# Input sparsification and LSTM layers around a gated cumulative-scan layer

A Trainium2 kernel in raw Bass, and a series of changes to it. Each change is traced through the code, then its result is given.

The kernel sparsifies the input, then runs LSTM layers and a gated layer built on cumulative scans. In `lstm`, 128 rounds of 8 time steps process the hidden units as two halves, `first` and `second`. PE adds bias, input and recurrent products into each half's PSUM banks; DVE transposes them through `GT` and adds their two parts into the `PRE` banks; ACT applies Tanh and Sigmoid, and DVE forms the new cell values, and the new hidden values as high and low fp16 parts in `H`. Pool scales the inputs of coming steps by `SXB` and adds `HH` back to the layer's input. Hand-overs between engines, and most dependent pairs on one engine, are ordered by semaphores, which PE, ACT and DVE compare mostly with the step number `now`.

## The inputs

The reference program's inputs, by name, type and shape:

~~~text
x: float32 [4, 1024, 512]
cond_1024: float32 [4, 512]
L1_cond_Wx: float32 [512, 2048]
L1_cond_Wh: float32 [512, 2048]
L1_cond_b: float32 [2048]
L2_cond_W_f: float32 [512, 512]
L2_cond_b_f: float32 [512]
L2_cond_W_i: float32 [512, 512]
L2_cond_b_i: float32 [512]
L2_cond_W_h: float32 [512, 512]
L2_cond_b_h: float32 [512]
L3_cond_Wx: float32 [512, 2048]
L3_cond_Wh: float32 [512, 2048]
L3_cond_b: float32 [2048]
~~~

## The kernel

This version passes the check below. Parts that the changes do not touch are left out, as marked.

~~~python
import concourse.bass as bass
from concourse import mybir
from contextlib import ExitStack
F32 = mybir.dt.float32
F16 = mybir.dt.float16
BF16 = mybir.dt.bfloat16
I32 = mybir.dt.int32
ALU = mybir.AluOpType
ACT = mybir.ActivationFunctionType
AX = mybir.AxisListType
B, T, D = 4, 1024, 512
P = 128
NC = D // P
Q = 32
NJ = P // Q
G4 = 4 * D
NG = 4 * NC
TB = T // P
U = 8
UB = U * B
ROUNDS = T // U
XCOLS = T * B
V = 4
VB = V * B
BETWEEN = 3
SUMS = NC * B
PREP = 6
XTAIL = 2 * UB
NF = NC // 2
RUNS = ((0, 3, 1), (0, 0, 3), (NF, 3, 1), (NF, 0, 3))
GA = NG // 2
USUAL = (2.0 ** -6, 1.0)
H_SCALE = 2.0 ** 7
W_TOP = 2.0 ** 13
BIG = 3.0e38
class Sems:
    def __init__(self, nc, ctx, prefix, names):
        self.h = {n: ctx.enter_context(nc.semaphore(prefix + n)) for n in names.split()}
    def __getitem__(self, n):
        return self.h[n]
def in_chip_order():
    at = 0
    for chunk, gate, n in RUNS:
        yield at, slice(gate, gate + n), slice(chunk, chunk + NF)
        at += n * NF
def load_weight(dst, src, sp, sem, chunks=range(NC)):
    v = src.rearrange("(k p) (g m) -> p k g m", p=P, g=4)
    for k in chunks:
        for at, gates, units in in_chip_order():
            n = (gates.stop - gates.start) * NF
            sp.dma_start(dst[:, k, at * P:(at + n) * P].rearrange("p (g m) -> p g m", m=NF * P),
                         v[:, k, gates, units.start * P:units.stop * P]).then_inc(sem, 16)
def load_and_sparsify(nc, m, x, cond, lstm_loads):
    with ExitStack() as ctx:
        s = Sems(nc, ctx, "a_", "x0 x1 cond weights id0 tp cpv cps one absd recs recl expd thd zs cum le "
                                "hot gat gate2 msk upd recp")
        tp = [ctx.enter_context(nc.psum_tensor(f"tp{i}", [P, 512], F32)) for i in range(8)]
        PART = 4
# ... lines 59 to 61 left out
        gm = ctx.enter_context(nc.sbuf_tensor("gm", [P, 2, T], F32))
        mk = ctx.enter_context(nc.sbuf_tensor("mk", [P, 2, T + 1], F32))
# ... lines 64 to 66 left out
        def col(k, n):
            return sm[:, k * n_tiles + n:k * n_tiles + n + 1]
        def xt(n):
            b, c = divmod(n, NC)
            return m.xa[:, c, 0:XCOLS].rearrange("p (t b) -> p b t", b=B)[:, b, :]
# ... lines 72 to 86 left out
        @block.gpsimd
        def _(pool):
            nc.gpsimd.memset(m.ident[:], 0.0).then_inc(s["id0"], 1)
            pool.wait_ge(s["id0"], 1)
            nc.gpsimd.affine_select(out=m.ident[:], in_=m.ident[:], compare_op=ALU.not_equal, fill=1.0,
                                    base=0, pattern=[[-1, P]], channel_multiplier=1).then_inc(s["id0"], 1)
            nc.gpsimd.memset(m.eps[:], 1e-8)
            nc.gpsimd.memset(m.xa_all[:, NC * XCOLS:], 0.0).then_inc(s["one"], 1)
            for i in range(2, n_tiles + 3):
                if i - 2 < n_tiles:
                    n = i - 2
                    pool.wait_ge(s["le"], n + 1)
                    if n >= 2:
                        pool.wait_ge(s["gat"], n - 1)
                    nc.gpsimd.tensor_tensor(dd[n % 2], mk[:, n % 2, 0:T], mk[:, n % 2, 1:T + 1], ALU.subtract).then_inc(s["hot"], 1)
                if i >= 3:
                    n = i - 3
                    pool.wait_ge(s["msk"], n + 1)
                    nc.gpsimd.tensor_tensor(xt(n), xt(n), gm[:, n % 2, :], ALU.mult).then_inc(s["upd"], 1)
        @block.tensor
        def _(pe):
            pe.wait_ge(s["id0"], 2)
            for n in range(B * TB):
                if n % PART == 0:
                    k = n // PART
                    pe.wait_ge(s[f"x{k % 2}"], 16 * (k // 2 + 1))
                if n >= 8:
                    pe.wait_ge(s["cpv"] if n % 2 == 0 else s["cps"], (n - 8) // 2 + 1)
                for c in range(NC):
                    last = nc.tensor.transpose(tp[n % 8][:, c * P:(c + 1) * P], ring[:, n % (2 * PART), c * P:(c + 1) * P], m.ident[:])
                last.then_inc(s["tp"], 1)
        def out_of(n):
            b, tb = divmod(n, TB)
            dst = m.xa[:, :, 0:XCOLS].rearrange("p c (t b) -> p c b t", b=B)[:, :, b, tb * P:(tb + 1) * P]
            return dst, tp[n % 8][:].rearrange("p (c t) -> p c t", c=NC)
        @block.scalar
        def _(act):
            def absolute(n):
                if n % NC == 0:
                    act.wait_ge(s["cpv"], (n // NC + 1) * TB // 2)
                    act.wait_ge(s["cps"], (n // NC + 1) * TB // 2)
                if n >= 4:
                    act.wait_ge(s["msk"], n - 3)
                nc.scalar.activation(ax[n % 4], xt(n), ACT.Abs, accum_out=col(0, n)).then_inc(s["absd"], 1)
            def exponential(n):
                act.wait_ge(s["recs"], n + 1)
                if n >= 2:
                    act.wait_ge(s["le"], n - 1)
                nc.scalar.activation(pi[n % 2], ax[n % 4], ACT.Exp, scale=col(2, n), accum_out=col(3, n)).then_inc(s["expd"], 1)
            def thresholds(n):
                act.wait_ge(s["recp"], n + 1)
                nc.scalar.activation(pi[n % 2], pi[n % 2], ACT.Copy, scale=col(4, n)).then_inc(s["thd"], 1)
            for i in range(n_tiles + 2):
                b, c = divmod(i, NC)
# ... lines 141 to 152 left out
        def _(dve):
# ... lines 154 to 157 left out
            def reciprocal(n):
                dve.wait_ge(s["absd"], n + 1)
                nc.vector.reciprocal(col(1, n), col(0, n)).then_inc(s["recl"], 1)
                dve.wait_ge(s["recl"], n + 1)
                nc.vector.tensor_scalar(col(2, n), col(1, n), 2.0, None, ALU.mult).then_inc(s["recs"], 1)
            def reciprocal_pi(n):
                dve.wait_ge(s["expd"], n + 1)
                nc.vector.reciprocal(col(4, n), col(3, n)).then_inc(s["recp"], 1)
            def cumulate(n):
                b, c = divmod(n, NC)
                dve.wait_ge(s["thd"], n + 1)
                nc.vector.tensor_tensor_scan(pi[n % 2], running, pi[n % 2], 0.0, ALU.mult, ALU.add).then_inc(s["cum"], 1)
                dve.wait_ge(s["cum"], n + 1)
                if n >= 2:
                    dve.wait_ge(s["hot"], n - 1)
                nc.vector.tensor_scalar(mk[:, n % 2, 1:T + 1], pi[n % 2], 0.001, m.cond[:, c, b:b + 1], ALU.add, ALU.is_le).then_inc(s["le"], 1)
            def mask(n):
                dve.wait_ge(s["hot"], n + 1)
                nc.vector.tensor_tensor_reduce(out=dd[n % 2], in0=dd[n % 2], in1=ax[n % 4], scale=1.0, scalar=0.0, op0=ALU.mult,
                                               op1=ALU.add, accum_out=col(5, n)).then_inc(s["gat"], 1)
                dve.wait_ge(s["gat"], n + 1)
                nc.vector.scalar_tensor_tensor(col(6, n), mk[:, n % 2, T:T + 1], BIG, col(5, n), ALU.mult, ALU.add).then_inc(s["gate2"], 1)
                dve.wait_ge(s["gate2"], n + 1)
                if n >= 2:
                    dve.wait_ge(s["upd"], n - 1)
                nc.vector.tensor_scalar(gm[:, n % 2, :], ax[n % 4], col(6, n), 1.0, ALU.is_ge, ALU.add).then_inc(s["msk"], 1)
            dve.wait_ge(s["cond"], 16 * NC)
            for i in range(n_tiles + 3):
                b, c = divmod(i, NC)
                if c == 0 and b < B:
                    for n in range(b * TB, (b + 1) * TB, 2):
                        dve.wait_ge(s["tp"], n + 1)
                        dst, src = out_of(n)
                        nc.vector.tensor_copy(dst, src).then_inc(s["cpv"], 1)
                if i < n_tiles:
                    reciprocal(i)
                if 2 <= i < n_tiles + 2:
                    cumulate(i - 2)
                if 1 <= i <= n_tiles:
                    reciprocal_pi(i - 1)
                if i >= 3:
                    mask(i - 3)
def lstm(nc, m, tag, x_all, weights, wh, b, wh_there, also_load=()):
    with ExitStack() as ctx:
        s = Sems(nc, ctx, tag, "bias biasd biasp exponent usual sxb xh xscaled xhi xw sq vmax root prep zero br0 ones amaxk amax amaxall cond dbl hi lo next "
                               "gates_a tr_a to_a pre_a preo_a g_a pr_a c_a tc_a hi_a h_a "
                               "gates_b tr_b to_b pre_b preo_b g_b pr_b c_b tc_b hi_b h_b xadd "
                               + " ".join(f"wh{k}" for k in range(wh_there, NC)))
        sbt = lambda n, shape, dt=F32: ctx.enter_context(nc.sbuf_tensor(tag + n, shape, dt))
        pst = lambda n: ctx.enter_context(nc.psum_tensor(tag + n, [P, 512], F32))
        M = NF * B
        H = sbt("H", [P, V, NC, Q], F16)
        HH = sbt("HH", [P, 2, V, NC * B])
        XC = sbt("XC", [P, NC, VB])
        SXB = sbt("SXB", [P, NC, VB])
        XH = sbt("XH", [P, 2, NC, Q], F16)
        ONES = sbt("ONES", [P, Q], BF16)
        BR = sbt("BR", [P, NJ, NG * Q], BF16)
        BF = sbt("BF", [NJ, NG * Q])
        BP = sbt("BP", [NJ, 3, NG * Q], BF16)
        GT = sbt("GT", [P, NG, Q])
        CS = sbt("CS", [P, NC, B])
        one_sig = sbt("one_sig", [P, 1])
        low, one_less, em = sbt("low", [P, 1]), sbt("one_less", [P, 1]), sbt("em", [P, 1])
        amaxk = sbt("amaxk", [P, 2 * NC])
        sums = sbt("sums", [P, SUMS])
        amax, amaxall = sbt("amax", [P, 2]), sbt("amaxall", [P, 2])
        usual_i = sbt("usual_i", [P, 1], I32)
        root, e2, rcp, rcpm, sc, sch, sx, common, inv, half_inv = (
            sbt(n, [P, 1]) for n in ("root", "e2", "rcp", "rcpm", "sc", "sch", "sx", "common", "inv", "half_inv"))
        class Half:
            def __init__(self, name, chunk):
                at = 0 if chunk == 0 else GA
                self.ks = range(chunk, chunk + NF)
                self.chunks = slice(chunk, chunk + NF)
                self.cols = slice(chunk * B, (chunk + NF) * B)
                self.banks = [pst(f"P{name}{i}") for i in range(2)]
                self.at, self.gif, self.o = at, (at, at + 3 * NF), (at + 3 * NF, at + 4 * NF)
                pre, state = pst("PRE" + name), sbt("GB" + name, [P, 6 * M])
                self.pre_gif, self.pre_o = pre[:, 0:3 * M], pre[:, 3 * M:4 * M]
                blocks = state[:].rearrange("p (n m) -> p n m", m=M)
                self.tanhs = state[:].rearrange("p (n two m) -> p n two m", two=2, m=M)[:, :, 0, :]
                self.i_f, self.g_c, self.c = self.tanhs[:, 1:3, :], blocks[:, 0:2, :], blocks[:, 1, :]
                self.products = sbt("PR" + name, [P, 2, M])[:]
                self.tanh_c = pst("TC" + name)[:, 0:M]
                self.sig_o = sbt("SIGO" + name, [P, M])
        first, second = Half("A", 0), Half("B", NF)
        wx_sb, stage, w16, wx16, junk = weights
        xt = x_all[:, 0:NC * XCOLS].rearrange("p (c n) -> p c n", c=NC)
        xt_ahead = x_all[:, 2 * VB:2 * VB + NC * XCOLS].rearrange("p (c n) -> p c n", c=NC)
        block = ctx.enter_context(nc.Block())
        tile_cols = lambda w, k, j, lo, hi: w[:, k, :].rearrange("p (gc j i) -> p gc j i", j=NJ, i=Q)[:, lo:hi, j, :]
        by_unit = lambda a: a.rearrange("p (c b) -> p c b", b=B)
        g_cols = lambda w, k: w[:, k, :].rearrange("p (h n) -> p h n", h=2)[:, :, 0:NF * P]
        parts = lambda a: a.rearrange("p c (u s b) -> p c u s b", s=2, b=B)
        def wh_arrived(eng, chunks=range(NC)):
            for k in chunks:
                if k >= wh_there:
                    eng.wait_ge(s[f"wh{k}"], 16 * len(RUNS))
        @block.sync
        def _(sp):
            for k in range(wh_there, NC):
                load_weight(stage, wh, sp, s[f"wh{k}"], [k])
            with nc.allow_non_contiguous_dma(reason="the bias in the order of the column tiles"):
                v = b.rearrange("(g c j i) -> j g c i", g=4, j=NJ, i=Q)
                for at, gates, units in in_chip_order():
                    for g in range(gates.start, gates.stop):
                        here = (at + (g - gates.start) * NF) * Q
                        sp.dma_start(BF[:, here:here + NF * Q].rearrange("p (c i) -> p c i", c=NF),
                                     v[:, g, units, :]).then_inc(s["bias"], 16)
            sp.wait_ge(s["br0"], 1)
# ... lines 269 to 277 left out
        @block.gpsimd
        def _(pool):
            def parts_of_x(x, buf, n):
                by_step = lambda a: a.rearrange("p c (u b) -> p c u b", b=B)
                hi, lo = parts(XH[:, buf])[:, :, :, 0, :], parts(XH[:, buf])[:, :, :, 1, :]
                nc.gpsimd.tensor_tensor(XC[:], x, SXB[:], ALU.mult).then_inc(s["xscaled"], 1)
                nc.gpsimd.tensor_tensor(hi, by_step(x), by_step(SXB[:]), ALU.mult).then_inc(s["xhi"], 1)
                pool.wait_ge(s["xscaled"], n)
                pool.wait_ge(s["xhi"], n)
                nc.gpsimd.tensor_tensor(lo, by_step(XC[:]), hi, ALU.subtract).then_inc(s["xh"], 1)
            nc.gpsimd.memset(BR[:], 0.0).then_inc(s["br0"], 1)
            nc.gpsimd.memset(ONES[:], 0.0).then_inc(s["ones"], 1)
            nc.gpsimd.memset(HH[:], 0.0).then_inc(s["xadd"], 2)
            pool.wait_ge(s["ones"], 1)
            nc.gpsimd.memset(ONES[0:3, :].rearrange("p (u s b) -> p u s b", s=2, b=B)[:, :, 0, :], 1.0).then_inc(s["ones"], 1)
            for k in range(NC):
                pool.wait_ge(s["amaxk"], k + 1)
                nc.gpsimd.tensor_scalar(g_cols(stage, k), g_cols(stage, k), 2.0, None, ALU.mult).then_inc(s["dbl"], 1)
            for k in range(NC):
                pool.wait_ge(s["amaxk"], NC + k + 1)
                nc.gpsimd.tensor_scalar(g_cols(wx_sb, k), g_cols(wx_sb, k), 2.0, None, ALU.mult).then_inc(s["dbl"], 1)
            pool.wait_ge(s["amax"], 2)
            nc.gpsimd.partition_all_reduce(amaxall[:], amax[:], P, bass.bass_isa.ReduceOp.max).then_inc(s["amaxall"], 1)
            pool.wait_ge(s["sxb"], 2)
            for n in range(2):
                if n:
                    pool.wait_ge(s["xh"], n)
                parts_of_x(xt[:, :, n * VB:(n + 1) * VB], n, n + 1)
            with pool.Fori(0, ROUNDS) as r:
                for v in range(2):
                    done = pool.snap(r * 2 + (v + 1))
                    pool.wait_ge(s["xw"], done)
                    pool.wait_ge(s["xh"], pool.snap(r * 2 + (v + 2)))
                    parts_of_x(xt_ahead[:, :, bass.ds(r * UB + v * VB, VB)], v, pool.snap(r * 2 + (v + 3)))
                    ready = pool.snap(r * U + (v * V + V + 1))
                    pool.wait_ge(s["h_a"], ready)
                    pool.wait_ge(s["h_b"], ready)
                    here = xt[:, :, bass.ds(r * UB + v * VB, VB)].rearrange("p c (u b) -> p c u b", b=B)
                    nc.gpsimd.tensor_tensor(here, here, HH[:, v].rearrange("p u (c b) -> p c u b", b=B), ALU.add).then_inc(s["xadd"], 1)
        @block.tensor
        def _(pe):
            half_cols = lambda half: slice(half.at * Q, (half.at + GA) * Q)
            def bias_product(half, buf):
                for j in range(NJ):
                    nc.tensor.matmul(half.banks[buf][Q * j:Q * (j + 1), 0:GA * Q], ONES[:], BR[:, j, half_cols(half)],
                                     start=True, stop=False, skip_group_check=True)
            def x_product(half, buf, k, part):
                for j in range(NJ):
                    last = nc.tensor.matmul(half.banks[buf][Q * j:Q * (j + 1), 0:GA * Q], XH[:, buf, k, :],
                                            wx16[:, k, part, j, half_cols(half)], start=False, stop=False, skip_group_check=True)
                return last
            def h_product(half, buf, u, k, part):
                rows = 2 * B * (u + 1)
                for j in range(NJ):
                    last = nc.tensor.matmul(half.banks[buf][Q * j:Q * j + rows, 0:GA * Q], H[:, u, k, 0:rows],
                                            w16[:, part, k, j, half_cols(half)], start=False,
                                            stop=(k == NC - 1 and part == 1), skip_group_check=True)
                return last
            x_order = [(half, k, part) for half in (first, second) for k in range(NC) for part in range(2)]
            of_first = [(k, part) for k in first.ks for part in range(2)]
            of_second = [(k, part) for k in second.ks for part in range(2)]
            in_between, rest = of_first[:BETWEEN], of_first[BETWEEN:]
            pe.wait_ge(s["biasp"], 16 * 3 * NJ)
            pe.wait_ge(s["ones"], 2)
            bias_product(first, 0)
            bias_product(second, 0)
            wh_arrived(pe)
            pe.wait_ge(s["dbl"], NC)
            pe.wait_ge(s["cond"], 1)
            for k in range(NC):
                for half in (first, second):
                    for j in range(NJ):
                        last = nc.tensor.matmul(half.banks[0][Q * j:Q * j + B, 0:GA * Q], CS[:, k, :],
# ... lines 351 to 359 left out
            with pe.Fori(0, ROUNDS) as r:
                for v in range(2):
                    for u in range(V):
                        now = pe.snap(r * U + (v * V + u + 1))
                        pe.wait_ge(s["h_a"], now)
                        for k, part in of_first:
                            h_product(first, v, u, k, part)
                        for k, part in in_between:
                            h_product(second, v, u, k, part)
                        pe.wait_ge(s["h_b"], now)
                        for k, part in of_second:
                            last = h_product(first, v, u, k, part)
                        last.then_inc(s["gates_a"], 1)
                        for k, part in rest + of_second:
                            last = h_product(second, v, u, k, part)
                        last.then_inc(s["gates_b"], 1)
                        if u == 0:
                            pe.wait_ge(s["xh"], pe.snap(r * 2 + (v + 2)))
                            bias_product(first, 1 - v)
                            bias_product(second, 1 - v)
                        for half, k, part in x_order[4 * u:4 * u + 4]:
                            last = x_product(half, 1 - v, k, part)
# ... lines 382 to 384 left out
        def _(act):
# ... lines 386 to 391 left out
            nc.scalar.activation(root[:], amaxall[:, 1:2], ACT.Sqrt).then_inc(s["root"], 1)
            act.wait_ge(s["prep"], PREP)
            act.wait_ge(s["sq"], SUMS)
            wh_arrived(act)
            for k in range(NC):
                act.wait_ge(s["dbl"], k + 1)
                for j in range(NJ):
                    last = nc.scalar.activation(w16[:, 0, k, j, :].rearrange("p (gc i) -> p gc i", i=Q),
                                                tile_cols(stage, k, j, 0, NG), ACT.Copy, scale=sch[:])
                last.then_inc(s["hi"], 1)
            for k in range(NC):
                act.wait_ge(s["dbl"], NC + k + 1)
                act.wait_ge(s["lo"], k + 1)
                act.wait_ge(s["cond"], k + 2)
                for j in range(NJ):
                    last = nc.scalar.activation(wx16[:, k, 0, j, :].rearrange("p (gc i) -> p gc i", i=Q),
                                                tile_cols(wx_sb, k, j, 0, NG), ACT.Copy, scale=sc[:])
                last.then_inc(s["hi"], 1)
            def steps(scale, half_scale):
                nc.scalar.activation(one_sig[:], m.eps[:], ACT.Sigmoid)
                with act.Fori(0, ROUNDS) as r:
                    for u in range(U):
                        now = act.snap(r * U + (u + 1))
                        act.wait_ge(s["pre_a"], now)
                        nc.scalar.activation(first.tanhs, first.pre_gif.rearrange("p (n m) -> p n m", n=3), ACT.Tanh,
                                             scale=half_scale).then_inc(s["g_a"], 1)
                        act.wait_ge(s["preo_a"], now)
                        nc.scalar.activation(first.sig_o[:], first.pre_o, ACT.Sigmoid, scale=scale)
                        act.wait_ge(s["c_a"], now)
                        nc.scalar.activation(first.tanh_c, first.c, ACT.Tanh, scale=0.5).then_inc(s["tc_a"], 1)
                        act.wait_ge(s["pre_b"], now)
                        nc.scalar.activation(second.tanhs, second.pre_gif.rearrange("p (n m) -> p n m", n=3), ACT.Tanh,
                                             scale=half_scale).then_inc(s["g_b"], 1)
                        act.wait_ge(s["preo_b"], now)
                        nc.scalar.activation(second.sig_o[:], second.pre_o, ACT.Sigmoid, scale=scale)
                        act.wait_ge(s["c_b"], now)
                        nc.scalar.activation(second.tanh_c, second.c, ACT.Tanh, scale=0.5).then_inc(s["tc_b"], 1)
            act.wait_ge(s["usual"], 1)
            usual = act.value_load(usual_i[0:1, 0:1], min_val=0, max_val=1)
            with act.If(usual != 0):
                steps(1.0 / (W_TOP * H_SCALE), 0.5 / (W_TOP * H_SCALE))
            with act.Else():
                steps(inv[:], half_inv[:])
        @block.vector
        def _(dve):
            nc.vector.memset(first.c, 0.0).then_inc(s["zero"], 1)
            nc.vector.memset(second.c, 0.0).then_inc(s["zero"], 1)
            nc.vector.memset(H[:], 0.0).then_inc(s["zero"], 1)
            nc.vector.memset(SXB[:], 1.0).then_inc(s["sxb"], 1)
            for k in range(NC):
                wh_arrived(dve, [k])
                nc.vector.tensor_reduce(amaxk[:, k:k + 1], stage[:, k, :], AX.X, ALU.max, apply_absolute_value=True).then_inc(s["amaxk"], 1)
            for k in range(NC):
                nc.vector.tensor_reduce(amaxk[:, NC + k:NC + k + 1], wx_sb[:, k, :], AX.X, ALU.max, apply_absolute_value=True).then_inc(s["amaxk"], 1)
            dve.wait_ge(s["amaxk"], 2 * NC)
            nc.vector.tensor_reduce(amax[:, 0:1], amaxk[:], AX.X, ALU.max, apply_absolute_value=True).then_inc(s["amax"], 1)
            dve.wait_ge(s["sq"], SUMS)
            nc.vector.tensor_reduce(amax[:, 1:2], sums[:], AX.X, ALU.max, apply_absolute_value=True).then_inc(s["amax"], 1)
            dve.wait_ge(s["bias"], 16 * 8)
            g_bias = BF[:].rearrange("p (h n) -> p h n", h=2)[:, :, 0:NF * Q]
            nc.vector.tensor_scalar(g_bias, g_bias, 2.0, None, ALU.mult).then_inc(s["biasd"], 1)
            dve.wait_ge(s["amaxall"], 1)
            nc.vector.tensor_scalar(e2[:].bitcast(I32), amaxall[:, 0:1].bitcast(I32), 0x7F800000, None, ALU.bitwise_and).then_inc(s["exponent"], 1)
            dve.wait_ge(s["exponent"], 1)
            nc.vector.tensor_scalar(e2[:], e2[:], 2.0 ** -80, 2.0 ** 80, ALU.max, ALU.min).then_inc(s["exponent"], 1)
            dve.wait_ge(s["exponent"], 2)
            nc.vector.tensor_scalar(low[:], e2[:], USUAL[0], None, ALU.is_ge).then_inc(s["exponent"], 1)
            dve.wait_ge(s["exponent"], 3)
            nc.vector.scalar_tensor_tensor(low[:], e2[:], USUAL[1], low[:], ALU.is_le, ALU.mult).then_inc(s["exponent"], 1)
# ... lines 461 to 463 left out
            dve.wait_ge(s["root"], 1)
            nc.vector.tensor_scalar(em[:].bitcast(I32), root[:].bitcast(I32), 0x7F800000, None, ALU.bitwise_and).then_inc(s["exponent"], 1)
            dve.wait_ge(s["exponent"], 7)
            nc.vector.tensor_scalar(em[:], em[:], H_SCALE, 2.0 ** 40, ALU.max, ALU.min).then_inc(s["exponent"], 1)
# ... lines 468 to 472 left out
            nc.vector.tensor_copy(usual_i[:], low[:]).then_inc(s["usual"], 1)
            nc.vector.tensor_scalar(sc[:], rcp[:], W_TOP, None, ALU.mult).then_inc(s["prep"], 1)
            nc.vector.tensor_scalar(sx[:], rcpm[:], H_SCALE * H_SCALE, None, ALU.mult).then_inc(s["prep"], 1)
            nc.vector.tensor_scalar(sch[:], rcpm[:], rcp[:], W_TOP * H_SCALE, ALU.mult, ALU.mult).then_inc(s["prep"], 1)
            nc.vector.tensor_scalar(common[:], rcpm[:], rcp[:], W_TOP * H_SCALE * H_SCALE, ALU.mult, ALU.mult).then_inc(s["prep"], 1)
            nc.vector.tensor_scalar(inv[:], em[:], e2[:], 1.0 / (W_TOP * H_SCALE * H_SCALE), ALU.mult, ALU.mult).then_inc(s["prep"], 1)
            nc.vector.tensor_scalar(half_inv[:], em[:], e2[:], 0.5 / (W_TOP * H_SCALE * H_SCALE), ALU.mult, ALU.mult).then_inc(s["prep"], 1)
            dve.wait_ge(s["prep"], PREP)
            nc.vector.tensor_scalar(CS[:].rearrange("p c b -> p (c b)"), m.cond[:].rearrange("p c b -> p (c b)"), common[:], None,
                                    ALU.mult).then_inc(s["cond"], 1)
            dve.wait_ge(s["sxb"], 1)
            nc.vector.tensor_scalar(SXB[:], SXB[:], sx[:], None, ALU.mult).then_inc(s["sxb"], 1)
            dve.wait_ge(s["biasd"], 1)
            nc.vector.tensor_scalar(BF[:], BF[:], common[0:NJ, :], None, ALU.mult).then_inc(s["biasd"], 1)
            dve.wait_ge(s["biasd"], 2)
            nc.vector.tensor_copy(BP[:, 0, :], BF[:]).then_inc(s["biasd"], 1)
# ... lines 489 to 506 left out
            dve.wait_ge(s["zero"], 3)
            nc.vector.memset(H[:, 0, 0:NF], 0.0).then_inc(s["h_a"], 1)
            nc.vector.memset(H[:, 0, NF:], 0.0).then_inc(s["h_b"], 1)
            def transposed(half, v, cols):
                lo, hi = cols
                return nc.vector.transpose(GT[:, lo:hi, :].rearrange("p g n -> p (g n)"), half.banks[v][:, (lo - half.at) * Q:(hi - half.at) * Q])
            def both_parts(dst, u, cols):
                lo, hi = cols
                at = 2 * B * u
                return nc.vector.tensor_tensor(by_unit(dst), GT[:, lo:hi, at:at + B], GT[:, lo:hi, at + B:at + 2 * B], ALU.add)
            def multiply(half):
                return nc.vector.scalar_tensor_tensor(half.products, half.i_f, 1.0, half.g_c, ALU.add, ALU.mult)
            def new_c(half):
                return nc.vector.scalar_tensor_tensor(half.c, half.products[:, 1, :], 0.5, half.products[:, 0, :], ALU.mult, ALU.add)
            def next_h(half, u):
                at = 2 * B * ((u + 1) % V)
                return H[:, (u + 1) % V, half.chunks, at:at + 2 * B]
            def whole_h(half, v, u):
                return nc.vector.tensor_tensor(HH[:, v, u, half.cols], half.sig_o[:], half.tanh_c, ALU.mult)
            def high_h(half, u):
                return nc.vector.scalar_tensor_tensor(next_h(half, u)[:, :, 0:B], by_unit(half.sig_o[:]), H_SCALE, by_unit(half.tanh_c),
                                                      ALU.mult, ALU.mult)
            def low_h(half, v, u):
                nxt = next_h(half, u)
                return nc.vector.scalar_tensor_tensor(nxt[:, :, B:2 * B], by_unit(HH[:, v, u, half.cols]), H_SCALE, nxt[:, :, 0:B],
                                                      ALU.mult, ALU.subtract)
            with dve.Fori(0, ROUNDS) as r:
                for v in range(2):
                    for u in range(V):
                        now = dve.snap(r * U + (v * V + u + 1))
                        if u == 0:
                            dve.wait_ge(s["xadd"], dve.snap(r * 2 + (v + 1)))
                        dve.wait_ge(s["gates_a"], now)
                        transposed(first, v, first.gif).then_inc(s["tr_a"], 1)
                        transposed(first, v, first.o).then_inc(s["to_a"], 1)
                        dve.wait_ge(s["tr_a"], now)
                        both_parts(first.pre_gif, u, first.gif).then_inc(s["pre_a"], 1)
                        dve.wait_ge(s["gates_b"], now)
                        transposed(second, v, second.gif).then_inc(s["tr_b"], 1)
                        dve.wait_ge(s["g_a"], now)
                        multiply(first).then_inc(s["pr_a"], 1)
                        dve.wait_ge(s["to_a"], now)
                        both_parts(first.pre_o, u, first.o).then_inc(s["preo_a"], 1)
                        dve.wait_ge(s["pr_a"], now)
                        new_c(first).then_inc(s["c_a"], 1)
                        dve.wait_ge(s["tr_b"], now)
                        both_parts(second.pre_gif, u, second.gif).then_inc(s["pre_b"], 1)
                        transposed(second, v, second.o).then_inc(s["to_b"], 1)
                        dve.wait_ge(s["tc_a"], now)
                        whole_h(first, v, u)
                        high_h(first, u).then_inc(s["hi_a"], 1)
                        dve.wait_ge(s["g_b"], now)
                        multiply(second).then_inc(s["pr_b"], 1)
                        dve.wait_ge(s["to_b"], now)
                        both_parts(second.pre_o, u, second.o).then_inc(s["preo_b"], 1)
                        dve.wait_ge(s["hi_a"], now)
                        low_h(first, v, u).then_inc(s["h_a"], 1)
                        dve.wait_ge(s["pr_b"], now)
                        new_c(second).then_inc(s["c_b"], 1)
                        dve.wait_ge(s["tc_b"], now)
                        whole_h(second, v, u)
                        high_h(second, u).then_inc(s["hi_b"], 1)
                        dve.wait_ge(s["hi_b"], now)
                        low_h(second, v, u).then_inc(s["h_b"], 1)
            dve.wait_ge(s["xadd"], 2 * ROUNDS + 2)
def gated_scan(nc, m, biases2, pad, weights, wx, wh, ahead):
    with ExitStack() as ctx:
        s = Sems(nc, ctx, "g_", "next tw cw z f i gs rg fn inm ni ln one lc ex0 ex1 sn hid sum out small")
        sbt = lambda n, shape, dt=F32: ctx.enter_context(nc.sbuf_tensor("g_" + n, shape, dt))
        banks = [ctx.enter_context(nc.psum_tensor(f"g_z{i}", [P, 512], F32)) for i in range(8)]
        TBB = P * B
        natural = m.natural_weights()
        wt = m.scratch[:, 0:3 * NC * D].rearrange("p (w k h) -> p w k h", w=3, k=NC)
        F = sbt("F", [P, 2, TBB])
        I = sbt("I", [P, 2, TBB])
        GS = sbt("GS", [P, TBB])
        LC = sbt("LC", [P, 2, T + 1])
        ni_buf = [m.scratch[:, 3 * NC * D + i * XCOLS:3 * NC * D + (i + 1) * XCOLS] for i in range(2)]
        items = [(c, n) for c in range(NC) for n in range(TB)]
        block = ctx.enter_context(nc.Block())
        row = lambda a, b: a.rearrange("p (t b) -> p b t", b=B)[:, b, :]
        lr = lambda c: m.xb[:, c, 0:XCOLS]
        def blocks_and_scans(on_block, on_first, on_second):
            for c, n in items:
                if c < NC:
                    on_block(c, n, c * TB + n)
                if 0 < c < NC:
                    (on_second if n % 2 else on_first)(c - 1, n // 2, (c - 1) * B + n // 2)
            c = NC - 1
            on_first(c, 0, c * B)
            for b in range(B):
                if b + 1 < B:
                    on_first(c, b + 1, c * B + b + 1)
                on_second(c, b, c * B + b)
        @block.sync
        def _(sp):
            with nc.allow_non_contiguous_dma(reason="small vectors, features to partitions"):
                for dst, src in biases2:
                    sp.dma_start(dst, src).then_inc(s["small"], 16)
            sp.wait_ge(s["small"], 16 * len(biases2))
            sp.wait_ge(s["z"], 3 * NC * TB)
            sp.wait_ge(s["out"], (NC - 1) * B)
            load_weight(weights[0], wx, sp, s["next"])
            load_weight(weights[1], wh, sp, s["next"], range(ahead))
            sp.wait_ge(s["next"], 16 * len(RUNS) * (NC + ahead))
        @block.gpsimd
        def _(pool):
            nc.gpsimd.memset(pad, 0.0)
            for q in range(NC * B):
                c, b = divmod(q, B)
                pool.wait_ge(s["sum"], q + 1)
                nc.gpsimd.tensor_tensor(row(lr(c), b), row(lr(c), b), row(m.xa[:, c, 0:XCOLS], b), ALU.add).then_inc(s["out"], 1)
        @block.tensor
# ... lines 620 to 640 left out
        def _(act):
            act.wait_ge(s["small"], 16 * len(biases2))
            def gates(c, blk, n):
                act.wait_ge(s["z"], 3 * n + 1)
                if n >= 2:
                    act.wait_ge(s["ni"], n - 1)
                nc.scalar.activation(F[:, n % 2], banks[n % 2][:], ACT.Sigmoid, bias=m.bias2[:, 0, c:c + 1]).then_inc(s["f"], 1)
                act.wait_ge(s["z"], 3 * n + 2)
                nc.scalar.activation(I[:, n % 2], banks[2 + n % 2][:], ACT.Sigmoid, bias=m.bias2[:, 1, c:c + 1]).then_inc(s["i"], 1)
                act.wait_ge(s["fn"], n + 1)
                nc.scalar.activation(lr(c)[:, blk * TBB:(blk + 1) * TBB], F[:, n % 2], ACT.Ln, bias=m.eps[:]).then_inc(s["ln"], 1)
            def exponentials(c, b, q):
                act.wait_ge(s["lc"], q + 1)
                lc = LC[:, q % 2]
                nc.scalar.activation(row(lr(c), b), lc[:, 0:T], ACT.Exp, scale=-1.0, bias=lc[:, T:T + 1]).then_inc(s["ex0"], 1)
                act.wait_ge(s["ex0"], q + 1)
                nc.scalar.activation(lc[:, 1:T + 1], lc[:, 1:T + 1], ACT.Exp).then_inc(s["ex1"], 1)
            blocks_and_scans(gates, exponentials, lambda c, b, q: None)
        @block.vector
        def _(dve):
# ... lines 661 to 684 left out
            def log_scan(c, b, q):
                dve.wait_ge(s["ln"], (c + 1) * TB)
                if q >= 2:
                    dve.wait_ge(s["sum"], q - 1)
                nc.vector.tensor_tensor_scan(LC[:, q % 2, 1:T + 1], running, row(lr(c), b), 0.0, ALU.mult, ALU.add).then_inc(s["lc"], 1)
            def hidden_scan(c, b, q):
                ni = row(ni_buf[c % 2], b)
                dve.wait_ge(s["ni"], (c + 1) * TB)
                dve.wait_ge(s["ex0"], q + 1)
                nc.vector.tensor_tensor(ni, ni, row(lr(c), b), ALU.mult).then_inc(s["sn"], 1)
                dve.wait_ge(s["sn"], q + 1)
                nc.vector.tensor_tensor_scan(row(lr(c), b), running, ni, 0.0, ALU.mult, ALU.add).then_inc(s["hid"], 1)
                dve.wait_ge(s["hid"], q + 1)
                dve.wait_ge(s["ex1"], q + 1)
                nc.vector.scalar_tensor_tensor(row(lr(c), b), LC[:, q % 2, 1:T + 1], m.cond[:, c, b:b + 1], row(lr(c), b),
                                               ALU.mult, ALU.add).then_inc(s["sum"], 1)
            blocks_and_scans(ratios, log_scan, hidden_scan)
def store(nc, m, out):
    with ExitStack() as ctx:
        s = Sems(nc, ctx, "s_", "tp cpv cps out")
        tp = [ctx.enter_context(nc.psum_tensor(f"s_tp{i}", [P, 512], F32)) for i in range(8)]
# ... lines 706 to 708 left out
        def _(pe):
            for n in range(B * TB):
                b, tb = divmod(n, TB)
                if n >= 8:
                    pe.wait_ge(s["cpv"] if n % 2 == 0 else s["cps"], (n - 8) // 2 + 1)
                for c in range(NC):
                    src = m.xb[:, c, 0:XCOLS].rearrange("p (t b) -> p b t", b=B)[:, b, tb * P:(tb + 1) * P]
                    last = nc.tensor.transpose(tp[n % 8][:, c * P:(c + 1) * P], src, m.ident[:])
                last.then_inc(s["tp"], 1)
        @block.vector
        def _(dve):
            for n in range(0, B * TB, 2):
                dve.wait_ge(s["tp"], n + 1)
                nc.vector.tensor_copy(xo[:, n, :], tp[n % 8][:]).then_inc(s["cpv"], 1)
        @block.scalar
        def _(act):
            for n in range(1, B * TB, 2):
                act.wait_ge(s["tp"], n + 1)
                nc.scalar.activation(xo[:, n, :], tp[n % 8][:], ACT.Copy).then_inc(s["cps"], 1)
        @block.sync
        def _(sp):
            for n in range(0, B * TB, 2):
                b, tb = divmod(n, TB)
                sp.wait_ge(s["cpv"], n // 2 + 1)
                sp.wait_ge(s["cps"], n // 2 + 1)
                sp.dma_start(out[b, tb * P:(tb + 2) * P, :].rearrange("(n p) d -> p n d", p=P), xo[:, n:n + 2, :]).then_inc(s["out"], 16)
            sp.wait_ge(s["out"], 16 * (B * TB // 2))
class Memory:
    def __init__(self, nc, ctx):
        sbt = lambda n, shape: ctx.enter_context(nc.sbuf_tensor(n, shape, F32))
# ... lines 739 to 749 left out
    def natural_weights(self):
        return self.scratch[:, NC * G4:NC * G4 + 3 * NC * D].rearrange("p (n d) -> p n d", d=D)
    def lstm_weights(self, region):
        half = NC * G4
        fp32 = [region[:, i * half:(i + 1) * half].rearrange("p (k n) -> p k n", k=NC) for i in range(2)]
        parts = self.scratch[:, 0:half].bitcast(F16).rearrange("p (s k j n) -> p s k j n", s=2, k=NC, j=NJ)
        x_parts = fp32[1].rearrange("p k n -> p (k n)").bitcast(F16).rearrange("p (k s j n) -> p k s j n", s=2, k=NC, j=NJ)
        return fp32 + [parts, x_parts, self.scratch[:, 0:8 * T].rearrange("p (n t) -> p n t", n=8)]
# ... lines 758 to 771 left out
_INS = ['x', 'cond_1024', 'L1_cond_Wx', 'L1_cond_Wh', 'L1_cond_b', 'L2_cond_W_f', 'L2_cond_b_f', 'L2_cond_W_i',
        'L2_cond_b_i', 'L2_cond_W_h', 'L2_cond_b_h', 'L3_cond_Wx', 'L3_cond_Wh', 'L3_cond_b']
def kernel(**inputs):
# ... lines 775 to 780 left out
    for name in _INS:
        a = _np.ascontiguousarray(inputs[name])
        arrays[f"in_{name}_dram"] = a
        args.append(nc.dram_tensor(f"in_{name}_dram", a.shape, _mybir.dt.from_np(a.dtype), kind="ExternalInput").ap())
    args.append(nc.dram_tensor("out_0_dram", (B, T, D), _mybir.dt.float32, kind="ExternalOutput").ap())
# ... lines 786 to 789 left out
~~~

## The check

Each version is built for the chip and then run in the instruction-level simulator with its race detector on. The run must end, and the outputs must be finite and agree with the reference within bounds. A version can fail by a data race (a PSUM bank conflict among them), a semaphore race, a deadlock, NaN or inf, wrong values, a read of memory that it has not written, or a refusal by the build. The simulator fills memory that was never written with NaN and refuses most reads of bytes that still belong to an earlier tile.

## Change 1, to the kernel above

~~~diff
--- before.py
+++ after.py
@@ -234,7 +234,8 @@
                 self.banks = [pst(f"P{name}{i}") for i in range(2)]
                 self.at, self.gif, self.o = at, (at, at + 3 * NF), (at + 3 * NF, at + 4 * NF)
                 pre, state = pst("PRE" + name), sbt("GB" + name, [P, 6 * M])
-                self.pre_gif, self.pre_o = pre[:, 0:3 * M], pre[:, 3 * M:4 * M]
+                self.pre_gif, self.pre_o = (pre[:, 0:3 * M], None) if chunk == 0 else (pre[:, M:4 * M], None)
+                self.pre = pre
                 blocks = state[:].rearrange("p (n m) -> p n m", m=M)
                 self.tanhs = state[:].rearrange("p (n two m) -> p n two m", two=2, m=M)[:, :, 0, :]
                 self.i_f, self.g_c, self.c = self.tanhs[:, 1:3, :], blocks[:, 0:2, :], blocks[:, 1, :]
@@ -242,6 +243,9 @@
                 self.tanh_c = pst("TC" + name)[:, 0:M]
                 self.sig_o = sbt("SIGO" + name, [P, M])
         first, second = Half("A", 0), Half("B", NF)
+        assert first.o[1] == second.gif[0]
+        first.pre_o, pre_o_and_gif, o_and_gif = second.pre[:, 0:M], second.pre[:, 0:4 * M], (first.o[0], second.gif[1])
+        second.pre_o = first.pre[:, 3 * M:4 * M]
         wx_sb, stage, w16, wx16, junk = weights
         xt = x_all[:, 0:NC * XCOLS].rearrange("p (c n) -> p c n", c=NC)
         xt_ahead = x_all[:, 2 * VB:2 * VB + NC * XCOLS].rearrange("p (c n) -> p c n", c=NC)
@@ -415,11 +419,10 @@
                         act.wait_ge(s["pre_a"], now)
                         nc.scalar.activation(first.tanhs, first.pre_gif.rearrange("p (n m) -> p n m", n=3), ACT.Tanh,
                                              scale=half_scale).then_inc(s["g_a"], 1)
-                        act.wait_ge(s["preo_a"], now)
+                        act.wait_ge(s["pre_b"], now)
                         nc.scalar.activation(first.sig_o[:], first.pre_o, ACT.Sigmoid, scale=scale)
                         act.wait_ge(s["c_a"], now)
                         nc.scalar.activation(first.tanh_c, first.c, ACT.Tanh, scale=0.5).then_inc(s["tc_a"], 1)
-                        act.wait_ge(s["pre_b"], now)
                         nc.scalar.activation(second.tanhs, second.pre_gif.rearrange("p (n m) -> p n m", n=3), ACT.Tanh,
                                              scale=half_scale).then_inc(s["g_b"], 1)
                         act.wait_ge(s["preo_b"], now)
@@ -538,27 +541,25 @@
                             dve.wait_ge(s["xadd"], dve.snap(r * 2 + (v + 1)))
                         dve.wait_ge(s["gates_a"], now)
                         transposed(first, v, first.gif).then_inc(s["tr_a"], 1)
-                        transposed(first, v, first.o).then_inc(s["to_a"], 1)
+                        transposed(first, v, first.o)
                         dve.wait_ge(s["tr_a"], now)
                         both_parts(first.pre_gif, u, first.gif).then_inc(s["pre_a"], 1)
                         dve.wait_ge(s["gates_b"], now)
                         transposed(second, v, second.gif).then_inc(s["tr_b"], 1)
                         dve.wait_ge(s["g_a"], now)
                         multiply(first).then_inc(s["pr_a"], 1)
-                        dve.wait_ge(s["to_a"], now)
-                        both_parts(first.pre_o, u, first.o).then_inc(s["preo_a"], 1)
+                        dve.wait_ge(s["tr_b"], now)
+                        both_parts(pre_o_and_gif, u, o_and_gif).then_inc(s["pre_b"], 1)
                         dve.wait_ge(s["pr_a"], now)
                         new_c(first).then_inc(s["c_a"], 1)
-                        dve.wait_ge(s["tr_b"], now)
-                        both_parts(second.pre_gif, u, second.gif).then_inc(s["pre_b"], 1)
                         transposed(second, v, second.o).then_inc(s["to_b"], 1)
+                        dve.wait_ge(s["to_b"], now)
+                        both_parts(second.pre_o, u, second.o).then_inc(s["preo_b"], 1)
                         dve.wait_ge(s["tc_a"], now)
                         whole_h(first, v, u)
                         high_h(first, u).then_inc(s["hi_a"], 1)
                         dve.wait_ge(s["g_b"], now)
                         multiply(second).then_inc(s["pr_b"], 1)
-                        dve.wait_ge(s["to_b"], now)
-                        both_parts(second.pre_o, u, second.o).then_inc(s["preo_b"], 1)
                         dve.wait_ge(s["hi_a"], now)
                         low_h(first, v, u).then_inc(s["h_a"], 1)
                         dve.wait_ge(s["pr_b"], now)
~~~

The change merges the additions for the first half's output gate and the second half's other gates into one write, and moves `second.pre_o` into the first half's PSUM bank. Two things are to be checked: whether `tr_b` also covers the uncounted `transposed(first, v, first.o)`, and whether DVE's accesses to each `PRE` bank stay ordered against ACT's reads of it.

`transposed(first, v, first.o)` writes `GT[:, 6:8, :]` uncounted. Behind it in DVE's strict FIFO queue come the addition into `first.pre_gif`, `transposed(second, v, second.gif)`, which raises `tr_b`, and `multiply(first)`. The merged addition reads `GT[:, 6:14, :]` after the wait on `tr_b`. The Trainium skill's page "VectorE: DVE Perf Modes" says that one intervening DVE instruction removes a stale read on that engine; three stand here, and `tr_b` comes from one of them, so both transposes are covered.

The first bank holds `first.pre_gif` in 0:24 and `second.pre_o` in 24:32. DVE writes 24:32 after `g_a`, raised by ACT's read of 0:24, and ACT returns only after `preo_b`. The next write of 0:24 follows `tc_b`, which ACT raises behind its Sigmoid of 24:32.

The second bank is written once a step, counted by `pre_b`. ACT's two reads follow that count, and the second raises `g_b`, which DVE takes before the next step. Raising `pre_b` needs only `g_a` from ACT, so the earlier ACT wait closes no circle.

Verdict: it passes the check.

Result: the version passed the check.

## Change 2, on top of change 1

~~~diff
--- before.py
+++ after.py
@@ -200,7 +200,7 @@
 def lstm(nc, m, tag, x_all, weights, wh, b, wh_there, also_load=()):
     with ExitStack() as ctx:
         s = Sems(nc, ctx, tag, "bias biasd biasp exponent usual sxb xh xscaled xhi xw sq vmax root prep zero br0 ones amaxk amax amaxall cond dbl hi lo next "
-                               "gates_a tr_a to_a pre_a preo_a g_a pr_a c_a tc_a hi_a h_a "
+                               "gates_a tr_a pre_a g_a pr_a c_a tc_a hi_a h_a "
                                "gates_b tr_b to_b pre_b preo_b g_b pr_b c_b tc_b hi_b h_b xadd "
                                + " ".join(f"wh{k}" for k in range(wh_there, NC)))
         sbt = lambda n, shape, dt=F32: ctx.enter_context(nc.sbuf_tensor(tag + n, shape, dt))
@@ -234,7 +234,7 @@
                 self.banks = [pst(f"P{name}{i}") for i in range(2)]
                 self.at, self.gif, self.o = at, (at, at + 3 * NF), (at + 3 * NF, at + 4 * NF)
                 pre, state = pst("PRE" + name), sbt("GB" + name, [P, 6 * M])
-                self.pre_gif, self.pre_o = (pre[:, 0:3 * M], None) if chunk == 0 else (pre[:, M:4 * M], None)
+                self.pre_gif, self.pre_o = (pre[:, 0:3 * M], None) if chunk == 0 else (pre[:, M:4 * M], pre[:, 4 * M:5 * M])
                 self.pre = pre
                 blocks = state[:].rearrange("p (n m) -> p n m", m=M)
                 self.tanhs = state[:].rearrange("p (n two m) -> p n two m", two=2, m=M)[:, :, 0, :]
@@ -245,7 +245,6 @@
         first, second = Half("A", 0), Half("B", NF)
         assert first.o[1] == second.gif[0]
         first.pre_o, pre_o_and_gif, o_and_gif = second.pre[:, 0:M], second.pre[:, 0:4 * M], (first.o[0], second.gif[1])
-        second.pre_o = first.pre[:, 3 * M:4 * M]
         wx_sb, stage, w16, wx16, junk = weights
         xt = x_all[:, 0:NC * XCOLS].rearrange("p (c n) -> p c n", c=NC)
         xt_ahead = x_all[:, 2 * VB:2 * VB + NC * XCOLS].rearrange("p (c n) -> p c n", c=NC)
~~~

The change places `second.pre_o` at columns `4 * M:5 * M` of the second half's own PSUM bank and drops the names `to_a` and `preo_a`. Two things are to be checked: whether no instruction still uses a dropped semaphore, and whether DVE's write of `second.pre_o` is ordered against ACT's reads of `first.pre_o` and `second.pre_gif` in that bank.

In the version it starts from, `transposed(first, v, first.o)` increments nothing, the merged addition raises `pre_b`, and ACT waits on `pre_b` for `first.pre_o`. No printed line looks up `to_a` or `preo_a`, so dropping the names is safe.

With `M` = 8, the second half's bank now holds `first.pre_o` in 0:8, `second.pre_gif` in 8:32 and `second.pre_o` in 32:40. After `pre_b`, ACT reads 0:8 by Sigmoid; after `c_a` and the Tanh of `first.c`, it reads 8:32 by the Tanh that raises `g_b`. DVE meanwhile raises `c_a` by `new_c(first)`, issues `transposed(second, v, second.o)`, waits for `to_b` and writes 32:40. Its last wait on ACT before that write is `g_a`, raised ahead of both reads; `tc_a` and `g_b` are taken only afterwards.

So the Tanh of `second.pre_gif` and DVE's write can overlap in one bank on all 128 partitions. The Trainium skill's page "PSUM — Partial Sum Buffer" forbids this even for disjoint columns: a chip raises a collision error, and the read can be spoiled.

Verdict: it fails with a data race.

Result: the version failed with a data race.

~~~text
PsumBankConflict: PSUM bank conflict (core 0): DVE WRITE(p_PREB) and the earlier Activation READ(p_PREB) both use PSUM bank 6, partitions 0-31, and nothing orders them: the earlier instruction is Activation instruction #118 and engine DVE is only synchronized with Activation instructions through #115. Two engines may not access one 2048-byte PSUM bank within the same 32-partition quadrant at the same time, reads included and whether or not their bytes overlap (here partitions 0-127 on Activation and 0-127 on DVE): the bank is one single-ported RAM per partition and the hardware does not arbitrate. On trn2 the NEFF runs to completion and NRT reports TRAINIUM_NC_ERROR_TYPE_PSUM_COLLISION (NRT_EXEC_COMPLETED_WITH_ERR, code 1004), a colliding read can return corrupted data and a colliding Activation or DVE write is mostly dropped; measured for every pairing of a PE write, an Activation read or write and a DVE read or write in one block, clean across quadrants and across banks. Order the two with a semaphore wait, or put them on different banks. (neuron-cc's scheduler fences such pairs, in a pass concourse does not run; Tile serializes the accesses to each PSUM bank.)
[cut]
~~~

## Change 3, to the kernel above

~~~diff
--- before.py
+++ after.py
@@ -200,8 +200,8 @@
 def lstm(nc, m, tag, x_all, weights, wh, b, wh_there, also_load=()):
     with ExitStack() as ctx:
         s = Sems(nc, ctx, tag, "bias biasd biasp exponent usual sxb xh xscaled xhi xw sq vmax root prep zero br0 ones amaxk amax amaxall cond dbl hi lo next "
-                               "gates_a tr_a to_a pre_a preo_a g_a pr_a c_a tc_a hi_a h_a "
-                               "gates_b tr_b to_b pre_b preo_b g_b pr_b c_b tc_b hi_b h_b xadd "
+                               "gates_a tr_a to_a pre_a preo_a g_a o_a pr_a c_a tc_a hi_a h_a "
+                               "gates_b tr_b to_b pre_b preo_b g_b o_b pr_b c_b tc_b hi_b h_b xadd "
                                + " ".join(f"wh{k}" for k in range(wh_there, NC)))
         sbt = lambda n, shape, dt=F32: ctx.enter_context(nc.sbuf_tensor(tag + n, shape, dt))
         pst = lambda n: ctx.enter_context(nc.psum_tensor(tag + n, [P, 512], F32))
@@ -416,14 +416,14 @@
                         nc.scalar.activation(first.tanhs, first.pre_gif.rearrange("p (n m) -> p n m", n=3), ACT.Tanh,
                                              scale=half_scale).then_inc(s["g_a"], 1)
                         act.wait_ge(s["preo_a"], now)
-                        nc.scalar.activation(first.sig_o[:], first.pre_o, ACT.Sigmoid, scale=scale)
+                        nc.scalar.activation(first.sig_o[:], first.pre_o, ACT.Sigmoid, scale=scale).then_inc(s["o_a"], 1)
                         act.wait_ge(s["c_a"], now)
                         nc.scalar.activation(first.tanh_c, first.c, ACT.Tanh, scale=0.5).then_inc(s["tc_a"], 1)
                         act.wait_ge(s["pre_b"], now)
                         nc.scalar.activation(second.tanhs, second.pre_gif.rearrange("p (n m) -> p n m", n=3), ACT.Tanh,
                                              scale=half_scale).then_inc(s["g_b"], 1)
                         act.wait_ge(s["preo_b"], now)
-                        nc.scalar.activation(second.sig_o[:], second.pre_o, ACT.Sigmoid, scale=scale)
+                        nc.scalar.activation(second.sig_o[:], second.pre_o, ACT.Sigmoid, scale=scale).then_inc(s["o_b"], 1)
                         act.wait_ge(s["c_b"], now)
                         nc.scalar.activation(second.tanh_c, second.c, ACT.Tanh, scale=0.5).then_inc(s["tc_b"], 1)
             act.wait_ge(s["usual"], 1)
@@ -552,21 +552,23 @@
                         dve.wait_ge(s["tr_b"], now)
                         both_parts(second.pre_gif, u, second.gif).then_inc(s["pre_b"], 1)
                         transposed(second, v, second.o).then_inc(s["to_b"], 1)
+                        dve.wait_ge(s["o_a"], now)
                         dve.wait_ge(s["tc_a"], now)
-                        whole_h(first, v, u)
                         high_h(first, u).then_inc(s["hi_a"], 1)
+                        whole_h(first, v, u).then_inc(s["hi_a"], 1)
                         dve.wait_ge(s["g_b"], now)
                         multiply(second).then_inc(s["pr_b"], 1)
                         dve.wait_ge(s["to_b"], now)
                         both_parts(second.pre_o, u, second.o).then_inc(s["preo_b"], 1)
-                        dve.wait_ge(s["hi_a"], now)
+                        dve.wait_ge(s["hi_a"], dve.snap(r * (2 * U) + (2 * (v * V + u) + 2)))
                         low_h(first, v, u).then_inc(s["h_a"], 1)
                         dve.wait_ge(s["pr_b"], now)
                         new_c(second).then_inc(s["c_b"], 1)
+                        dve.wait_ge(s["o_b"], now)
                         dve.wait_ge(s["tc_b"], now)
-                        whole_h(second, v, u)
+                        whole_h(second, v, u).then_inc(s["hi_b"], 1)
                         high_h(second, u).then_inc(s["hi_b"], 1)
-                        dve.wait_ge(s["hi_b"], now)
+                        dve.wait_ge(s["hi_b"], dve.snap(r * (2 * U) + (2 * (v * V + u) + 2)))
                         low_h(second, v, u).then_inc(s["h_b"], 1)
             dve.wait_ge(s["xadd"], 2 * ROUNDS + 2)
 def gated_scan(nc, m, biases2, pad, weights, wx, wh, ahead):
~~~

The change adds semaphores `o_a` and `o_b` for the output sigmoids, counts `whole_h` as well as `high_h` on `hi_a` and `hi_b`, and swaps those two calls for the first half. Two things are to be checked: whether the new thresholds before `low_h` require both of the step's increments, and whether ACT can reach `o_a` and `o_b` before DVE's waits on them.

`high_h` and `whole_h` now each add 1, so `hi_a` and `hi_b` rise by 2 a step. `now` is `r * U + (v * V + u + 1)`, and the new threshold `r * (2 * U) + (2 * (v * V + u) + 2)` is exactly twice that: 2 in the first step, 2048 in the last of 1024. A step's pair starts from 2 * `now` - 2, so the wait opens only after both increments, in either order. `low_h` reads `HH` from `whole_h` and the high part of `H` from `high_h`; both are complete. The swapped calls write different tensors and share only inputs.

ACT raises `o_a` after `preo_a`, which DVE raises before its wait on `o_a`, needing only `g_a` from ACT. Likewise DVE raises `preo_b` after `g_b` and before its wait on `o_b`.

Within a step ACT raises `g_a`, `o_a`, `tc_a`, `g_b`, `o_b`, `tc_b`, and DVE waits on them in that same order. Each time DVE has already raised the `pre`, `preo` or `c` count that ACT needs, so no circle can close.

Verdict: it passes the check.

Result: the version passed the check.

## Change 4, on top of change 3

~~~diff
--- before.py
+++ after.py
@@ -560,7 +560,7 @@
                         multiply(second).then_inc(s["pr_b"], 1)
                         dve.wait_ge(s["to_b"], now)
                         both_parts(second.pre_o, u, second.o).then_inc(s["preo_b"], 1)
-                        dve.wait_ge(s["hi_a"], dve.snap(r * (2 * U) + (2 * (v * V + u) + 2)))
+                        dve.wait_ge(s["hi_a"], now)
                         low_h(first, v, u).then_inc(s["h_a"], 1)
                         dve.wait_ge(s["pr_b"], now)
                         new_c(second).then_inc(s["c_b"], 1)
~~~

The change lowers DVE's wait on `hi_a` before `low_h(first, v, u)` from the doubled step count to `now`. Two things are to be checked: whether the current step's `whole_h` write of `HH` is complete when `low_h` reads it, and whether the current step's `high_h` write of `H` is complete by then too.

In the version it starts from, `high_h(first, u)` and then `whole_h(first, v, u)` each raise `hi_a` by 1. In the first step the count starts at 0: `high_h` makes it 1 and `whole_h` makes it 2. `now` is 1, so the lowered wait opens on `high_h` alone. The waits on `g_b` and `to_b` in between come from work that follows neither call. `low_h` reads `HH[:, v, u, half.cols]`, which `whole_h` writes, and no wait orders that read behind the write.

The high part of `H` is covered in that first step, by the one increment the wait does require. In the second step the count is already 2 and `now` is 2, so the wait covers neither write, and `H` is unordered too. The fault on `HH` is met first because it exists in step one.

By the Trainium skill's page "VectorE: DVE Perf Modes", one intervening DVE instruction removes such a stale read, and `multiply(second)` and an addition intervene here. A chip would not be harmed; the check's rule is broken, with a data race on `HH`.

Verdict: it fails with a data race.

Result: the version failed with a data race.

~~~text
RaceCondition: Single-core race (core 0)
READ(p_HH) without proper synchronization with prior op WRITE(p_HH) which is DVE instruction #247, but this READ is only synchronized with DVE instructions through #246.
Prior Instruction I-2266 : DVE TensorTensor out=[dt.float32@p_HH_set:[[128, 128], [1, 8]]] in=[dt.float32@p_SIGOA_set:[[8, 128], [1, 8]], dt.float32@p_TCA_set:[[512, 128], [1, 8]]] op=AluOpType.mult  update:S[p_hi_a]++1
[cut]
~~~
